# A change to a kernel

A Trainium2 kernel in Tile. Each change is traced through the code before it is run; then its result is given, and at the end why.

## The kernel

This version passes the check below.

~~~python
from contextlib import ExitStack
import concourse.bass as bass
import concourse.tile as tile
from concourse import mybir
from concourse.bass import ts
from concourse.masks import make_identity
from concourse._compat import with_exitstack
F32 = mybir.dt.float32
F32R = mybir.dt.float32r
AF = mybir.ActivationFunctionType
ALU = mybir.AluOpType
AX = mybir.AxisListType
PSUM = bass.MemoryType.PSUM
P = 128
LN_EPS = 1e-5
Q_EPS = 1e-6
CLAMP_LO = 1e-8
CLAMP_HI = 1.0 - 1e-8
@with_exitstack
def kernel_body(
    ctx: ExitStack,
    tc: tile.TileContext,
    x: bass.AP,
    gru_wT: bass.AP,
    gru_b: bass.AP,
    fus_wT: bass.AP,
    fus_b: bass.AP,
    gamma: bass.AP,
    beta: bass.AP,
    fc_wT: bass.AP,
    ffn_ln_w: bass.AP,
    ffn_ln_b: bass.AP,
    proj_wT: bass.AP,
    out: bass.AP,
):
    nc = tc.nc
    B, S, H = x.shape
    L = gru_wT.shape[0]
    F = fc_wT.shape[1]
    NC_ = H // P
    NT = S // P
    NF = F // P
    NQ = F // 512
    NP_ = NF // NC_
    const = ctx.enter_context(tc.tile_pool(name="const", bufs=1))
    small = ctx.enter_context(tc.tile_pool(name="small", bufs=8))
    wpool = ctx.enter_context(tc.tile_pool(name="wts", bufs=1))
    hp = ctx.enter_context(tc.tile_pool(name="h", bufs=6))
    dram = ctx.enter_context(tc.tile_pool(name="x1", bufs=1, space=bass.MemoryType.DRAM))
    rec = ExitStack()
    ctx.push(rec)
    fusp = rec.enter_context(tc.tile_pool(name="fus", bufs=1))
    tokp = rec.enter_context(tc.tile_pool(name="tok", bufs=11))
    xsp = rec.enter_context(tc.tile_pool(name="xs", bufs=9))
    stgp = rec.enter_context(tc.tile_pool(name="stg", bufs=4))
    x1 = [[dram.tile([P, H], F32, tag=f"x1_{b}_{t}", name=f"x1_{b}_{t}") for t in range(NT)] for b in range(B)]
    gw = [wpool.tile([P, NC_, H], F32, tag=f"w{l}", name=f"gw{l}") for l in range(L)]
    xs = {}
    def load_x(use, b, t):
        xs[use, b, t] = xsp.tile([P, H], F32, tag="xs", name=f"x{use}_{b}_{t}")
        nc.sync.dma_start(out=xs[use, b, t], in_=x[b, ts(t, P), :])
    def load_gw(l):
        nc.scalar.dma_start(out=gw[l], in_=gru_wT[l].rearrange("(c p) h -> p c h", p=P))
    gb = const.tile([P, L, NC_], F32, name="gb")
    gam = const.tile([P, NC_], F32, name="gam")
    bet = const.tile([P, NC_], F32, name="bet")
    fb = const.tile([P, H], F32, name="fb")
    lnw = const.tile([P, NF], F32, name="lnw")
    lnb = const.tile([P, NF], F32, name="lnb")
    for t in range(NT):
        load_x("n", 0, t)
    load_gw(0)
    nc.scalar.dma_start(out=gb, in_=gru_b)
    nc.scalar.dma_start(out=gam, in_=gamma)
    nc.scalar.dma_start(out=bet, in_=beta)
    for t in range(NT):
        load_x("n", 1, t)
    fw = fusp.tile([P, 2 * NC_, H], F32, name="fw")
    nc.scalar.dma_start(out=fb, in_=fus_b.broadcast_to([P, H]))
    nc.scalar.dma_start(out=fw, in_=fus_wT.rearrange("(c p) h -> p c h", p=P))
    for l in range(1, L):
        load_gw(l)
    nc.scalar.dma_start(out=lnw, in_=ffn_ln_w)
    nc.scalar.dma_start(out=lnb, in_=ffn_ln_b)
    ident = const.tile([P, P], F32, name="ident")
    make_identity(nc, ident)
    ones = const.tile([P, P], F32, name="ones")
    nc.vector.memset(ones, 1.0)
    mhalf = const.tile([P, 1], F32, name="mhalf")
    nc.vector.memset(mhalf, -0.5)
    ngb = const.tile([P, L, NC_], F32, name="ngb")
    def stats(parts, name, rs=None):
        st = small.tile([P, NQ, 6], F32, tag="st", name=f"st_{name}")
        for i, p in enumerate(parts):
            nc.vector.bn_stats(st[:, i, :], p)
        mv = small.tile([P, 2], F32, tag="mv", name=f"mv_{name}")
        nc.vector.bn_aggr(mv, st[:, : len(parts), :].rearrange("p n s -> p (n s)"))
        ve = small.tile([P, 1], F32, tag="ve", name=f"ve_{name}")
        nc.vector.tensor_scalar(ve, mv[:, 1:2], LN_EPS, None, ALU.add)
        if rs is None:
            rs = small.tile([P, 1], F32, tag="rs", name=f"rs_{name}")
        nc.gpsimd.tensor_tensor(rs, ve, mhalf, ALU.pow)
        return mv[:, 0:1], rs
    def normalise(dst, src, mu_rs):
        nc.vector.tensor_scalar(dst, src, mu_rs[0], mu_rs[1], ALU.subtract, ALU.mult)
    def ternary(dst, w, hi_lo):
        nc.vector.tensor_scalar(dst, w, hi_lo[1], None, ALU.is_lt)
        nc.vector.scalar_tensor_tensor(dst, w, hi_lo[0], dst.bitcast(F32), ALU.is_gt, ALU.subtract)
    def fc_part(i):
        return fc_wT[ts(i % NC_, P), ts(i // NC_, 512)]
    def proj_part(i):
        return proj_wT[ts(i, P), :]
    NW = NQ * NC_
    fcq, pwq = [], []
    with rec, tc.manual_schedule():
        zp = rec.enter_context(tc.tile_pool(name="z", bufs=14))
        gp = rec.enter_context(tc.tile_pool(name="gate", bufs=3))
        ps_u = rec.enter_context(tc.tile_pool(name="ps_u", bufs=3, space=PSUM))
        ps_t = rec.enter_context(tc.tile_pool(name="ps_t", bufs=3, space=PSUM))
        ps_f = rec.enter_context(tc.tile_pool(name="ps_f", bufs=2, space=PSUM))
        nc.vector.tensor_scalar(ngb, gb, -1.0, None, ALU.mult)
        now = [0]
        state = {}
        xT = {}
        rsv = {}
        turns, backs = [], []
        class Tokens(list):
            def append(self, tile_):
                super().append(tile_)
                self.at = now[0] + 2
        def ready(at):
            if isinstance(at, Tokens):
                return len(at) == NT and at.at <= now[0]
            return at <= now[0]
        def shares(cap_t, cap_b):
            mid, last = [], []
            for q, cap in ((turns, cap_t), (backs, cap_b)):
                for _ in range(cap):
                    if not q or not ready(q[0][0]):
                        break
                    m, e = q.pop(0)[1]()
                    if m is not None:
                        mid.append(m)
                    last.append(e)
            return mid, last
        def tokens(source, tok, rs, name):
            def go():
                src = source()
                mu, r = stats([src], name, rs)
                if tok is None:
                    return None, lambda: None
                nmr = small.tile([P, 1], F32, tag="nmr", name=f"nmr_{name}")
                def mid():
                    nc.vector.scalar_tensor_tensor(nmr, mu, -1.0, r, ALU.mult, ALU.mult)
                def last():
                    tile_ = tokp.tile([P, H], F32, tag="tok", name=f"tok_{name}")
                    nc.scalar.activation(tile_, src, AF.Identity, bias=nmr, scale=r)
                    tok.append(tile_)
                return mid, last
            return go
        def turned(zs, t, name):
            def source():
                pt = ps_t.tile([P, H], F32, tag="pt", name=f"pt_{name}")
                for c in range(NC_):
                    nc.tensor.transpose(pt[:, ts(c, P)], zs[c][:, ts(t, P)], ident)
                return pt
            return source
        def back(toks, dst, c, affine, name):
            def go():
                pf = ps_f.tile([P, S], F32, tag="pf", name=f"pf_{name}")
                for t in range(NT):
                    nc.tensor.transpose(pf[:, ts(t, P)], toks[t][:, ts(c, P)], ident)
                def last():
                    if affine:
                        nc.scalar.activation(
                            dst()[:, c, :], pf, AF.Identity,
                            bias=bet[:, c : c + 1], scale=gam[:, c : c + 1],
                        )
                    else:
                        nc.scalar.copy(dst()[:, c, :], pf)
                return None, last
            return go
        def norm(s, zs, tag):
            toks, at = Tokens(), now[0]
            def dst():
                if s not in state:
                    state[s] = hp.tile([P, NC_, S], F32, tag="h", name=f"h_{s[0]}{s[1]}")
                return state[s]
            for t in range(NT):
                turns.append([at + 1, tokens(turned(zs, t, f"{tag}_{t}"), toks, None, f"{tag}_{t}")])
            for c in range(NC_):
                backs.append([toks, back(toks, dst, c, True, f"{tag}_{c}")])
        def norm_last(s, tag):
            rsv[s] = small.tile([P, NT], F32, tag="rsv", name=f"rsv_{tag}")
            zs = [state[s][:, c, :] for c in range(NC_)]
            for t in range(NT):
                turns.append([now[0] + 1, tokens(turned(zs, t, f"{tag}_{t}"), None, rsv[s][:, t : t + 1], f"{tag}_{t}")])
        def norm_x(b, at, gap):
            toks = Tokens()
            def dst():
                if b not in xT:
                    xT[b] = hp.tile([P, NC_, S], F32, tag="h", name=f"xT_{b}")
                return xT[b]
            for t in range(NT):
                xturns.append([at + gap * t, tokens(lambda t=t: xs["n", b, t], toks, None, f"x{b}_{t}")])
            for c in range(NC_):
                xbacks.append([toks, back(toks, dst, c, False, f"x{b}_{c}")])
        xturns, xbacks = [], []
        def x_shares():
            mid, last = [], []
            for q in (xturns, xbacks):
                if q and ready(q[0][0]):
                    m, e = q.pop(0)[1]()
                    if m is not None:
                        mid.append(m)
                    last.append(e)
            return mid, last
        extra = []
        def slot(work=None, cap_t=1, cap_b=1):
            end = work() if work is not None else None
            mid, last = shares(cap_t, cap_b)
            m, e = x_shares()
            if end is not None:
                end(mid + m)
            else:
                for f in mid + m:
                    f()
            for f in last + e:
                f()
            if extra and extra[0][0] <= now[0]:
                extra.pop(0)[1]()
            now[0] += 1
        def gates(h, l, o, name, scans):
            def work():
                u = ps_u.tile([P, S], F32, tag="u", name=f"u_{name}")
                for c in range(NC_):
                    nc.tensor.matmul(
                        u, lhsT=gw[l][:, c, ts(o, P)], rhs=h[:, c, :],
                        start=(c == 0), stop=(c == NC_ - 1),
                    )
                z = zp.tile([P, S], F32, tag="z", name=f"z_{name}")
                t = gp.tile([P, S], F32, tag="t", name=f"t_{name}")
                a = gp.tile([P, S], F32, tag="a", name=f"a_{name}")
                nc.scalar.activation(a, u, AF.Sigmoid, bias=ngb[:, l, o : o + 1], scale=-1.0)
                nc.scalar.activation(z, u, AF.Sigmoid, bias=gb[:, l, o : o + 1])
                nc.scalar.activation(t, u, AF.Tanh, bias=gb[:, l, o : o + 1])
                def end(mid):
                    nc.vector.tensor_scalar(a, a, CLAMP_HI, CLAMP_LO, ALU.min, ALU.max)
                    nc.vector.tensor_tensor(z, z, t, ALU.mult)
                    for f in mid:
                        f()
                    scans(a, z)
                return end
            return work
        def scan(dst, a, z, backward):
            d = slice(None, None, -1) if backward else slice(None)
            nc.vector.tensor_tensor_scan(dst[:, d], a[:, d], z[:, d], 0.0, ALU.mult, ALU.add)
        def first_layer(b):
            zf, zb = [], []
            h = xT[b]
            for o in range(NC_):
                def scans(a, z, o=o):
                    f = zp.tile([P, S], F32, tag="z", name=f"zf_{b}_{o}")
                    scan(f, a, z, False)
                    scan(z, a, z, True)
                    zf.append(f)
                    zb.append(z)
                slot(gates(h, 0, o, f"{b}_0_{o}", scans))
            state[b, 0] = xT.pop(b)
            now[0] -= 1
            norm((b, 0), zf, f"{b}0_0")
            norm((b, 1), zb, f"{b}1_0")
            now[0] += 1
        def layer(s, l):
            zs = []
            h = state[s]
            for o in range(NC_):
                def scans(a, z, o=o):
                    scan(z, a, z, s[1] == 1)
                    zs.append(z)
                    if l < L - 1:
                        nc.vector.tensor_tensor(z, z, h[:, o, :], ALU.add)
                    elif o == NC_ - 1:
                        for c in range(NC_):
                            nc.vector.tensor_tensor(h[:, c, :], zs[c], h[:, c, :], ALU.add)
                slot(gates(h, l, o, f"{s[0]}{s[1]}_{l}_{o}", scans))
            now[0] -= 1
            if l < L - 1:
                norm(s, zs, f"{s[0]}{s[1]}_{l}")
            else:
                norm_last(s, f"{s[0]}{s[1]}_{l}")
            now[0] += 1
        def fusion(b):
            hs = [state.pop((b, 0)), state.pop((b, 1))]
            rs = [rsv.pop((b, 0)), rsv.pop((b, 1))]
            for t in range(NT):
                def work(t=t):
                    xt = xs["f", b, t]
                    nc.vector.tensor_tensor(xt, xt, fb, ALU.add)
                    pus = []
                    for d in range(2):
                        pu = ps_u.tile([P, H], F32, tag="u", name=f"pu_{b}_{t}_{d}")
                        for c in range(NC_):
                            nc.tensor.matmul(
                                pu, lhsT=hs[d][:, c, ts(t, P)], rhs=fw[:, d * NC_ + c, :],
                                start=(c == 0), stop=(c == NC_ - 1),
                            )
                        pus.append(pu)
                    def end(mid):
                        for f in mid:
                            f()
                        for d in range(2):
                            nc.vector.scalar_tensor_tensor(
                                xt, pus[d], rs[d][:, t : t + 1], xt, ALU.mult, ALU.add
                            )
                        nc.sync.dma_start(out=x1[b][t], in_=xt)
                    return end
                slot(work, 2, 2)
        def settle(*keys):
            while any(k not in state for k in keys) or turns or backs:
                slot(None, 2, 2)
        sums = {n: const.tile([P, NW], F32, name=f"sums_{n}") for n in ("fc", "pw")}
        limits = {}
        def staged(part, i, name):
            w = stgp.tile([P, 512], F32, tag="stg", name=f"{name}_{i}")
            nc.sync.dma_start(out=w, in_=part(i))
            return w
        def absolute(part, i, name):
            w = staged(part, i, f"{name}a")
            nc.scalar.activation(w, w, AF.Abs, accum_out=sums[name][:, i : i + 1])
        def threshold(name):
            tot = const.tile([P, 1], F32, name=f"tot_{name}")
            nc.vector.tensor_reduce(tot, sums[name], AX.X, ALU.add)
            pth = ps_u.tile([P, 512], F32, tag="u", name=f"pth_{name}")
            nc.tensor.matmul(pth[:, 0:1], lhsT=ones, rhs=tot, start=True, stop=True)
            absmean = const.tile([P, 1], F32, name=f"absmean_{name}")
            nc.vector.tensor_scalar(absmean, pth[:, 0:1], 1.0 / (H * F), Q_EPS, ALU.mult, ALU.add)
            hi = const.tile([P, 1], F32, name=f"hi_{name}")
            nc.vector.tensor_scalar(hi, absmean, 0.5, None, ALU.mult)
            lo = const.tile([P, 1], F32, name=f"lo_{name}")
            nc.vector.tensor_scalar(lo, absmean, -0.5, None, ALU.mult)
            limits[name] = (hi, lo)
        def quantised(made, part, i, name, new):
            if i % NC_ == 0:
                made.append(new(i // NC_))
            w = staged(part, i, f"{name}b")
            ternary(made[-1][:, i % NC_, :], w, limits[name])
        def new_fc(i):
            return wpool.tile([P, NC_, 512], F32R, tag=f"w{i}", name=f"fcq{i}")
        def new_pw(i):
            return hp.tile([P, NP_, 512], F32R, tag="h", name=f"pwq{i}")
        def fold_fusion():
            pb = ps_u.tile([P, H], F32, tag="u", name="pb")
            for k in range(2 * NC_):
                c = k % NC_
                nc.tensor.matmul(
                    pb, lhsT=bet[:, c : c + 1].broadcast_to([P, P]), rhs=fw[:, k, :],
                    start=(k == 0), stop=(k == 2 * NC_ - 1),
                )
            nc.vector.tensor_tensor(fb, pb, fb, ALU.add)
            for k in range(2 * NC_):
                c = k % NC_
                nc.vector.tensor_scalar(fw[:, k, :], fw[:, k, :], gam[:, c : c + 1], None, ALU.mult)
            for d in range(2):
                pm = ps_u.tile([P, H], F32, tag="u", name=f"pm_{d}")
                for c in range(NC_):
                    nc.tensor.matmul(
                        pm, lhsT=ones, rhs=fw[:, d * NC_ + c, :], start=(c == 0), stop=(c == NC_ - 1),
                    )
                for c in range(NC_):
                    w = fw[:, d * NC_ + c, :]
                    nc.vector.scalar_tensor_tensor(w, pm, -1.0 / H, w, ALU.mult, ALU.add)
        def load_pair(use, b):
            for t in range(NT):
                load_x(use, b, t)
        norm_x(0, 0, 0)
        norm_x(1, 0, 0)
        while len(xbacks) > NC_:
            slot()
        first_layer(0)
        while xbacks:
            slot()
        first_layer(1)
        fold_fusion()
        settle((0, 0), (0, 1), (1, 0), (1, 1))
        for b in range(0, B, 2):
            last_pair = b + 2 == B
            if b == 0:
                for name, part in (("fc", fc_part), ("pw", proj_part)):
                    for i in range(NW):
                        extra.append([0, lambda n=name, p=part, i=i: absolute(p, i, n)])
                    extra.append([0, lambda n=name: threshold(n)])
            if last_pair:
                at = now[0]
                for i in range(NW):
                    extra.append([at + 16 * (i // NC_), lambda i=i: quantised(fcq, fc_part, i, "fc", new_fc)])
                for i in range(2 * NC_):
                    extra.insert((i // NC_ + 1) * 2 * NC_ - NC_ + i % NC_, [at, lambda i=i: quantised(pwq, proj_part, i, "pw", new_pw)])
            for l in range(1, L):
                for s in ((b, 0), (b, 1), (b + 1, 0), (b + 1, 1)):
                    if l == L - 1 and not last_pair and s[1] == 0:
                        norm_x(s[0] + 2, now[0], 1)
                    if l == L - 2 and not last_pair and s[1] == 1:
                        load_pair("n", s[0] + 2)
                    layer(s, l)
            load_pair("f", b)
            if not last_pair:
                first_layer(b + 2)
            else:
                settle()
            load_pair("f", b + 1)
            fusion(b)
            if not last_pair:
                first_layer(b + 3)
            fusion(b + 1)
        while extra:
            extra.pop(0)[1]()
        for i in range(2 * NC_, NW):
            quantised(pwq, proj_part, i, "pw", new_pw)
    xpool = ctx.enter_context(tc.tile_pool(name="xres", bufs=3))
    pwp = ctx.enter_context(tc.tile_pool(name="rows", bufs=1))
    xres = {}
    tokp = ctx.enter_context(tc.tile_pool(name="ytok", bufs=4))
    ypool = ctx.enter_context(tc.tile_pool(name="y", bufs=2))
    gpool = ctx.enter_context(tc.tile_pool(name="g", bufs=2))
    accp = ctx.enter_context(tc.tile_pool(name="acc", bufs=1))
    ps_h = ctx.enter_context(tc.tile_pool(name="ps_h", bufs=2, space=PSUM))
    ps_x = ctx.enter_context(tc.tile_pool(name="ps_x", bufs=2, space=PSUM))
    ps_o = ctx.enter_context(tc.tile_pool(name="ps_o", bufs=1, space=PSUM))
    parts = []
    for v, name in ((lnw, "lnw"), (lnb, "lnb")):
        hi = const.tile([P, NF], F32R, name=f"{name}_hi")
        lo = const.tile([P, NF], F32R, name=f"{name}_lo")
        nc.vector.tensor_copy(hi, v)
        nc.vector.tensor_tensor(lo, v, hi.bitcast(F32), ALU.subtract)
        parts.append((hi, lo))
    def block_in(b):
        xres[b] = xpool.tile([P, NT, H], F32, tag="x1", name=f"xr{b}")
        for t in range(NT):
            nc.sync.dma_start(out=xres[b][:, t, :], in_=x1[b][t])
        srcs = [xres[b][:, t, :] for t in range(NT)]
        found = [stats([s], f"y{b}_{t}") for t, s in enumerate(srcs)]
        toks = []
        for t in range(NT):
            tok = tokp.tile([P, H], F32, tag="tok", name=f"ytok_{b}_{t}")
            normalise(tok, srcs[t], found[t])
            toks.append(tok)
        hi = ypool.tile([P, NC_, S], F32R, tag="yhi", name=f"yhi_{b}")
        lo = ypool.tile([P, NC_, S], F32R, tag="ylo", name=f"ylo_{b}")
        for c in range(NC_):
            px = ps_x.tile([P, S], F32, tag="px", name=f"py_{b}_{c}")
            for t in range(NT):
                nc.tensor.transpose(px[:, ts(t, P)], toks[t][:, ts(c, P)], ident)
            nc.scalar.copy(hi[:, c, :], px)
            nc.vector.tensor_tensor(lo[:, c, :], px, hi.bitcast(F32)[:, c, :], ALU.subtract)
        return hi, lo
    ys = {0: block_in(0), 1: block_in(1)}
    rows = []
    for (hi, lo), name in zip(parts, ("c1", "c2")):
        pc = ps_x.tile([P, H], F32, tag="px", name=f"p_{name}")
        for k in range(NF):
            for i, part in enumerate((hi, lo)):
                nc.tensor.matmul(
                    pc, lhsT=part[:, k : k + 1].broadcast_to([P, P]), rhs=pwq[k // NP_][:, k % NP_, :],
                    start=(k == 0 and i == 0), stop=(k == NF - 1 and i == 1),
                )
        row = pwp.tile([P, H], F32, tag=name, name=name)
        nc.scalar.copy(row, pc)
        rows.append(row)
    c1, c2 = rows
    def ffn(b):
        yhi, ylo = ys.pop(b)
        for t in range(NT):
            xt = xres[b][:, t, :]
            nc.gpsimd.tensor_tensor(xt, xt, c2, ALU.add)
        po = [ps_o.tile([P, H], F32, tag=f"po{t}", name=f"po_{b}_{t}") for t in range(NT)]
        acc = accp.tile([P, S], F32, tag="acc", name=f"acc_{b}")
        acc2 = accp.tile([P, S], F32, tag="acc2", name=f"acc2_{b}")
        def fc(k):
            ph = ps_h.tile([P, S], F32, tag="ph", name=f"ph_{b}_{k}")
            for c in range(NC_):
                w = fcq[k // NP_][:, c, ts(k % NP_, P)]
                nc.tensor.matmul(ph, lhsT=w, rhs=yhi[:, c, :], start=(c == 0), stop=False)
                nc.tensor.matmul(ph, lhsT=w, rhs=ylo[:, c, :], start=False, stop=(c == NC_ - 1))
            g = gpool.tile([P, S], F32, tag="g", name=f"g_{b}_{k}")
            nc.scalar.activation(g, ph, AF.Gelu)
            ghi = gpool.tile([P, S], F32R, tag="ghi", name=f"ghi_{b}_{k}")
            nc.scalar.activation(ghi, g, AF.Copy, scale=lnw[:, k : k + 1])
            sq = gpool.tile([P, S], F32, tag="sq", name=f"sq_{b}_{k}")
            nc.scalar.activation(sq, g, AF.Square)
            glo = gpool.tile([P, S], F32R, tag="glo", name=f"glo_{b}_{k}")
            nc.vector.scalar_tensor_tensor(
                glo, g, lnw[:, k : k + 1], ghi.bitcast(F32), ALU.mult, ALU.subtract
            )
            return g, sq, ghi, glo
        prev = None
        for k in range(NF + 1):
            cur = fc(k) if k < NF else None
            if prev is not None:
                g, sq, ghi, glo = prev
                kp = k - 1
                for t in range(NT):
                    for i, part in enumerate((ghi, glo)):
                        nc.tensor.matmul(
                            po[t], lhsT=part[:, ts(t, P)], rhs=pwq[kp // NP_][:, kp % NP_, :],
                            start=(kp == 0 and i == 0), stop=(kp == NF - 1 and i == 1),
                        )
                if kp == 0:
                    first = (g, sq)
                elif kp == 1:
                    nc.vector.tensor_tensor(acc, first[0], g, ALU.add)
                    nc.vector.tensor_tensor(acc2, first[1], sq, ALU.add)
                else:
                    nc.vector.tensor_tensor(acc, acc, g, ALU.add)
                    nc.vector.tensor_tensor(acc2, acc2, sq, ALU.add)
            prev = cur
        pst = ps_x.tile([P, 512], F32, tag="px", name=f"pst_{b}")
        for t in range(NT):
            for i, v in enumerate((acc, acc2)):
                nc.tensor.matmul(
                    pst[:, 2 * t + i : 2 * t + i + 1], lhsT=v[:, ts(t, P)], rhs=ones[:, 0:1],
                    start=True, stop=True,
                )
        sums = small.tile([P, NT, 2], F32, tag="sums", name=f"sums_{b}")
        nc.vector.tensor_scalar(
            sums, pst[:, 0 : 2 * NT].rearrange("p (t i) -> p t i", i=2), 1.0 / F, None, ALU.mult
        )
        nmu = small.tile([P, NT], F32, tag="nmu", name=f"nmu_{b}")
        nc.vector.tensor_scalar(nmu, sums[:, :, 0], -1.0, None, ALU.mult)
        var = small.tile([P, NT], F32, tag="var", name=f"var_{b}")
        nc.vector.tensor_tensor(var, nmu, sums[:, :, 0], ALU.mult)
        nc.vector.tensor_tensor(var, var, sums[:, :, 1], ALU.add)
        nc.vector.tensor_scalar(var, var, 0.0, LN_EPS, ALU.max, ALU.add)
        rsg = small.tile([P, NT], F32, tag="rsg", name=f"rsg_{b}")
        nc.gpsimd.tensor_tensor(rsg, var, mhalf.broadcast_to([P, NT]), ALU.pow)
        for t in range(NT):
            xt = xres[b][:, t, :]
            cen = gpool.tile([P, H], F32, tag="sq", name=f"cen_{b}_{t}")
            nc.vector.scalar_tensor_tensor(cen, c1, nmu[:, t : t + 1], po[t], ALU.mult, ALU.add)
            nc.vector.scalar_tensor_tensor(xt, cen, rsg[:, t : t + 1], xt, ALU.mult, ALU.add)
            nc.sync.dma_start(out=out[b, ts(t, P), :], in_=xt)
    for b in range(B):
        ffn(b)
        if b + 2 < B:
            ys[b + 2] = block_in(b + 2)
def kernel(**inputs):
    import numpy as _np
    import concourse.bacc as _bacc
    import concourse.tile as _tile
    from concourse.bass_utils import run_bass_kernel_spmd as _run
    L = 4
    def cols(v):
        return v.reshape(-1, P).T
    x = _np.asarray(inputs["x"])
    cond = _np.asarray(inputs["cond_1024"])[:L]
    laid = {
        "x": x,
        "gru_wT": _np.asarray(inputs["ctx_1024"])[:L].transpose(0, 2, 1),
        "gru_b": cond.reshape(L, -1, P).transpose(2, 0, 1),
        "fus_wT": _np.asarray(inputs["L0_xcond_fusion_W"]).T,
        "fus_b": _np.asarray(inputs["L0_xcond_fusion_b"]).reshape(1, -1),
        "gamma": cols(_np.asarray(inputs["L0_xcond_ln_gamma"])),
        "beta": cols(_np.asarray(inputs["L0_xcond_ln_beta"])),
        "fc_wT": _np.asarray(inputs["L0_ffn_W_fc"]).T,
        "ffn_ln_w": cols(_np.asarray(inputs["L0_ffn_ln_w"])),
        "ffn_ln_b": cols(_np.asarray(inputs["L0_ffn_ln_b"])),
        "proj_wT": _np.asarray(inputs["L0_ffn_W_proj"]).T,
    }
    nc = _bacc.Bacc("TRN2", target_bir_lowering=False, num_devices=1)
    arrays, args = {}, []
    for name, a in laid.items():
        a = _np.ascontiguousarray(a)
        arrays[f"in_{name}_dram"] = a
        args.append(
            nc.dram_tensor(f"in_{name}_dram", a.shape, mybir.dt.from_np(a.dtype), kind="ExternalInput").ap()
        )
    args.append(nc.dram_tensor("out_0_dram", x.shape, F32, kind="ExternalOutput").ap())
    with _tile.TileContext(nc) as tc:
        kernel_body(tc, *args)
    r = _run(nc, [arrays], core_ids=[0])
    return r.results[0]["out_0_dram"]
~~~

## The check

Each version is built for the chip and then run in the instruction-level simulator with its race detector on. The run must end, and the outputs must be finite and agree with the reference within bounds. A version can fail by a data race, a semaphore race, a deadlock, NaN or inf, wrong values, a read of memory that it has not written, or a refusal by the build. The simulator fills memory that was never written with NaN and refuses most reads of bytes that still belong to an earlier tile. Tile gives a tile its slot at its first write; tiles of one tag take their slots in the order in which the code first writes them, while other ready work may be reordered; a deadlock over slots is found when the kernel is built.

## Change 1, to the kernel above

~~~diff
--- before.py
+++ after.py
@@ -113,7 +113,7 @@
     NW = NQ * NC_
     fcq, pwq = [], []
     with rec, tc.manual_schedule():
-        zp = rec.enter_context(tc.tile_pool(name="z", bufs=14))
+        zp = rec.enter_context(tc.tile_pool(name="z", bufs=18))
         gp = rec.enter_context(tc.tile_pool(name="gate", bufs=3))
         ps_u = rec.enter_context(tc.tile_pool(name="ps_u", bufs=3, space=PSUM))
         ps_t = rec.enter_context(tc.tile_pool(name="ps_t", bufs=3, space=PSUM))
@@ -138,11 +138,22 @@
                 for _ in range(cap):
                     if not q or not ready(q[0][0]):
                         break
-                    m, e = q.pop(0)[1]()
-                    if m is not None:
-                        mid.append(m)
-                    last.append(e)
+                    take(q, mid, last)
             return mid, last
+        left = {}
+        def queue(q, key, at, go):
+            left[key] = left.get(key, 0) + 1
+            q.append((at, key, go))
+        def take(q, mid, last):
+            _, key, go = q.pop(0)
+            left[key] -= 1
+            m, e = go()
+            if m is not None:
+                mid.append(m)
+            last.append(e)
+        def need(*keys):
+            while any(left.get(k) for k in keys):
+                slot(None, 2, 2)
         def tokens(source, tok, rs, name):
             def go():
                 src = source()
@@ -187,14 +198,14 @@
                     state[s] = hp.tile([P, NC_, S], F32, tag="h", name=f"h_{s[0]}{s[1]}")
                 return state[s]
             for t in range(NT):
-                turns.append([at + 1, tokens(turned(zs, t, f"{tag}_{t}"), toks, None, f"{tag}_{t}")])
+                queue(turns, s, at + 1, tokens(turned(zs, t, f"{tag}_{t}"), toks, None, f"{tag}_{t}"))
             for c in range(NC_):
-                backs.append([toks, back(toks, dst, c, True, f"{tag}_{c}")])
+                queue(backs, s, toks, back(toks, dst, c, True, f"{tag}_{c}"))
         def norm_last(s, tag):
             rsv[s] = small.tile([P, NT], F32, tag="rsv", name=f"rsv_{tag}")
             zs = [state[s][:, c, :] for c in range(NC_)]
             for t in range(NT):
-                turns.append([now[0] + 1, tokens(turned(zs, t, f"{tag}_{t}"), None, rsv[s][:, t : t + 1], f"{tag}_{t}")])
+                queue(turns, s, now[0] + 1, tokens(turned(zs, t, f"{tag}_{t}"), None, rsv[s][:, t : t + 1], f"{tag}_{t}"))
         def norm_x(b, at, gap):
             toks = Tokens()
             def dst():
@@ -202,18 +213,15 @@
                     xT[b] = hp.tile([P, NC_, S], F32, tag="h", name=f"xT_{b}")
                 return xT[b]
             for t in range(NT):
-                xturns.append([at + gap * t, tokens(lambda t=t: xs["n", b, t], toks, None, f"x{b}_{t}")])
+                queue(xturns, b, at + gap * t, tokens(lambda t=t: xs["n", b, t], toks, None, f"x{b}_{t}"))
             for c in range(NC_):
-                xbacks.append([toks, back(toks, dst, c, False, f"x{b}_{c}")])
+                queue(xbacks, b, toks, back(toks, dst, c, False, f"x{b}_{c}"))
         xturns, xbacks = [], []
         def x_shares():
             mid, last = [], []
             for q in (xturns, xbacks):
                 if q and ready(q[0][0]):
-                    m, e = q.pop(0)[1]()
-                    if m is not None:
-                        mid.append(m)
-                    last.append(e)
+                    take(q, mid, last)
             return mid, last
         extra = []
         def slot(work=None, cap_t=1, cap_b=1):
@@ -227,8 +235,8 @@
                     f()
             for f in last + e:
                 f()
-            if extra and extra[0][0] <= now[0]:
-                extra.pop(0)[1]()
+            if extra:
+                extra.pop(0)()
             now[0] += 1
         def gates(h, l, o, name, scans):
             def work():
@@ -256,6 +264,7 @@
             d = slice(None, None, -1) if backward else slice(None)
             nc.vector.tensor_tensor_scan(dst[:, d], a[:, d], z[:, d], 0.0, ALU.mult, ALU.add)
         def first_layer(b):
+            need(b)
             zf, zb = [], []
             h = xT[b]
             for o in range(NC_):
@@ -272,6 +281,7 @@
             norm((b, 1), zb, f"{b}1_0")
             now[0] += 1
         def layer(s, l):
+            need(s)
             zs = []
             h = state[s]
             for o in range(NC_):
@@ -291,6 +301,7 @@
                 norm_last(s, f"{s[0]}{s[1]}_{l}")
             now[0] += 1
         def fusion(b):
+            need((b, 0), (b, 1))
             hs = [state.pop((b, 0)), state.pop((b, 1))]
             rs = [rsv.pop((b, 0)), rsv.pop((b, 1))]
             for t in range(NT):
@@ -316,9 +327,6 @@
                         nc.sync.dma_start(out=x1[b][t], in_=xt)
                     return end
                 slot(work, 2, 2)
-        def settle(*keys):
-            while any(k not in state for k in keys) or turns or backs:
-                slot(None, 2, 2)
         sums = {n: const.tile([P, NW], F32, name=f"sums_{n}") for n in ("fc", "pw")}
         limits = {}
         def staged(part, i, name):
@@ -373,48 +381,45 @@
         def load_pair(use, b):
             for t in range(NT):
                 load_x(use, b, t)
+        def freed(l):
+            for i in range(l * NC_, (l + 1) * NC_):
+                extra.append(lambda i=i: quantised(fcq, fc_part, i, "fc", new_fc))
+            if l < 2:
+                for i in range(l * NC_, (l + 1) * NC_):
+                    extra.append(lambda i=i: quantised(pwq, proj_part, i, "pw", new_pw))
         norm_x(0, 0, 0)
         norm_x(1, 0, 0)
-        while len(xbacks) > NC_:
-            slot()
         first_layer(0)
-        while xbacks:
-            slot()
         first_layer(1)
         fold_fusion()
-        settle((0, 0), (0, 1), (1, 0), (1, 1))
         for b in range(0, B, 2):
             last_pair = b + 2 == B
             if b == 0:
                 for name, part in (("fc", fc_part), ("pw", proj_part)):
                     for i in range(NW):
-                        extra.append([0, lambda n=name, p=part, i=i: absolute(p, i, n)])
-                    extra.append([0, lambda n=name: threshold(n)])
-            if last_pair:
-                at = now[0]
-                for i in range(NW):
-                    extra.append([at + 16 * (i // NC_), lambda i=i: quantised(fcq, fc_part, i, "fc", new_fc)])
-                for i in range(2 * NC_):
-                    extra.insert((i // NC_ + 1) * 2 * NC_ - NC_ + i % NC_, [at, lambda i=i: quantised(pwq, proj_part, i, "pw", new_pw)])
+                        extra.append(lambda n=name, p=part, i=i: absolute(p, i, n))
+                    extra.append(lambda n=name: threshold(n))
             for l in range(1, L):
+                if last_pair:
+                    freed(l - 1)
                 for s in ((b, 0), (b, 1), (b + 1, 0), (b + 1, 1)):
                     if l == L - 1 and not last_pair and s[1] == 0:
                         norm_x(s[0] + 2, now[0], 1)
                     if l == L - 2 and not last_pair and s[1] == 1:
                         load_pair("n", s[0] + 2)
                     layer(s, l)
+            if last_pair:
+                freed(L - 1)
             load_pair("f", b)
             if not last_pair:
                 first_layer(b + 2)
-            else:
-                settle()
             load_pair("f", b + 1)
             fusion(b)
             if not last_pair:
                 first_layer(b + 3)
             fusion(b + 1)
         while extra:
-            extra.pop(0)[1]()
+            extra.pop(0)()
         for i in range(2 * NC_, NW):
             quantised(pwq, proj_part, i, "pw", new_pw)
     xpool = ctx.enter_context(tc.tile_pool(name="xres", bufs=3))
~~~

### Trace

1. Hunks in order.
 - `zp` grows from 14 to 18 slots of tag `z`.
 - `take`, `queue`, `left` and `need` are added; queue entries become `(at, key, go)`.
 - `norm`, `norm_last` and `norm_x` enqueue through `queue`, keyed by `s` or by `b`.
 - `x_shares` uses `take`.
 - `extra` loses its time stamps.
 - `first_layer`, `layer` and `fusion` call `need`.
 - `settle` is removed, with its call after `fold_fusion()` and the one in the last pair, as are the two `xbacks` loops.
 - `freed(l)` queues the quantising per layer.
 - Tags touched include `z`, `tok` (11), `h` (6), `xs` (9), `w0..w3`, `stg`; PSUM `pt` (3), `pf` (2), `u` (3).

2. Sizes. `inputs` shapes are not printed, but the pools fix them. `ps_h` 2 + `ps_x` 2 + NT tags `po` fill 8 banks with NT=4, S=512. The 16-slot stride `16 * (i // NC_)` over four sequences gives NC_=4. Tags `w{i}` match L=4, NQ=4, so NW=16. B must be at least 4: with B=2 the old `extra.insert` would put `pw` quantising ahead of its `threshold`.

3. Space. In KiB per partition: wts 32, h 48, fus 16, tok 22, xs 18, stg 8, z 36, gate 12, const about 4, small about 3. That is near 199 of the roughly 208 the Trainium skill gives as usable. No refusal here.

4. Do keys collide or counts miss? `norm_x` uses an int, the rest use tuples, and `left[key]` falls in `take` at the pop. Each popped item emits its PE work in `go()` and its ACT work in the same slot, before `need` can return. Readers therefore follow their writers in code order. Closed by `left[key] -= 1` and `for f in last + e: f()`.

5. Start-up by slot number.
 - x0 turns run in slots 0-3, x1 turns in 4-7.
 - `self.at = now[0] + 2` makes x0 backs ready at 5, so they take 5-8. `need(0)` ends with now=9.
 - `first_layer(0)` takes 9-12, with x1 backs in 9-12, so `need(1)` adds nothing.
 - `first_layer(1)` takes 13-16, with turns of (0,0) in the same slots.
 - Up to here the schedule equals the old one. z tiles reach 15, under 18.

6. After `fold_fusion`, `need((0,0))` runs slots with caps 2,2.
 - Slot 17: turns (0,1)_0,1.
 - Slot 18: turns (0,1)_2,3 and backs (0,0)_0,1.
 - Slot 19: turns (1,0)_0,1 and backs (0,0)_2,3.
 - It ends at now=20, leaving six turns queued: (1,0)_2,3 and (1,1)_0..3. The removed `settle` used to empty both queues here.

7. Does the backlog shrink? Each layer call takes 4 slots and adds 4 turns; caps 1,1 remove 4. Slots 20-25 finish the old six, so the turns of layer 1 (0,0) run in 26-29 instead of 24-27. The two-slot lag stays. Backs of (0,0) run in 32-35, of (0,1) in 36-39, and so on, each just before its layer, so `need` never adds another slot. Layer 3 begins at slot 52.

8. Layer 2 then gives:
 - turns (0,1) 46-49, (1,0) 50-53, (1,1) 54-57;
 - backs (0,1) 52-55, (1,0) 56-59, (1,1) 60-63.

 At slot 52 `norm_x(s[0] + 2, now[0], 1)` adds x2 turns in 52-55. Its backs are ready at 57 and take 57-60.

9. Do the 11 `tok` slots suffice? A token is released after the fourth back of its group, since each back reads all four tokens.
 - Entering 52: (0,1) 4, (1,0) 2, total 6.
 - 52: (1,0)_2, x_0, total 8. 53: (1,0)_3, x_1, total 10.
 - 54: (1,1)_0 makes 11. The `pf` copy follows, then x_2 is a twelfth.

 That twelfth waits for back (0,1)_3 in slot 55. Its `pf` is free because the slot-53 copy precedes x_2 on ACT, so PE reaches that back and frees four. This is only a stall: total 8 after x_2.
 - 55: (1,1)_1, x_3, total 10. 56: (1,1)_2, total 11.
 - 57: (1,1)_3 is a twelfth again, with (1,0) 4, (1,1) 3 and x 4 held.

10. Can slot 57 be released? `for f in last + e` puts the token activation first on ACT, then the copy of `pf` (1,0)_1, then the copy of `pf` x_0.
 - PE in slot 57 fills both `pf` buffers, because `x_shares` adds its back in the same slot.
 - In slot 58 PE needs a third `pf` for back (1,0)_2. It waits for an ACT copy that stands behind the blocked token.
 - The token needs (1,0) released, by back (1,0)_3 in slot 59, or x released, by slot 60. Both lie behind slot 58 on PE.

 The Trainium skill's PSUM page calls ScalarE's queue strict FIFO and the TensorE page keeps MATMULs in program order, so with the instructions issued in code order neither engine steps past its blocked one. This is a cycle: ACT token, PE back, `pf`, ACT copy.

11. Does the cycle exist before the change? Drained by `settle`, the turns of (1,1) ran two slots earlier relative to layer 3. In the same numbering they were 52-55, with backs (1,0) in 53-56. The twelfth token was x_3 in slot 55, behind that slot's `pf` copy, and back (1,0)_3 in 56 found a free `pf`. So that version only stalled, and the lag is what closes the loop. The one escape would be the builder moving the copies ahead of the token. The code is under `tc.manual_schedule()`, whose body is not printed; its name and the hand-placed `mid`/`last` lists indicate code order.

12. Remaining places.
 - `freed(l - 1)` queues `fcq` on tag `w{l-1}` after every use of `gw[l-1]` has been emitted.
 - The first two `pwq` tiles take the two spare `h` slots beside four states.
 - 34 absolute and threshold entries fit in the first pair's 48 layer slots, so `limits` exist before `quantised`.
 - `fusion` waits for the `rsv` turns through `need`.

 No value fault is found.

13. Weighing: data order holds wherever instructions can run. The slot cycle at slot 57 is met on code order in the first pair's last layer, and should be found when the kernel is built. The forecast is a deadlock over `tok` and `pf`. The doubt is whether the scheduler reorders ACT work.

Verdict before the run: it deadlocks (chance of passing: 17 in 100).

### Result

The version deadlocked.

~~~text
DeadlockException: Deadlock detected!
Tile xf_1_1_2841 (needed by I-2842, InstDMACopy from kernel.py::61) is waiting for a slot of tag 'xs' of pool 'xs' (bufs=9); all of that tag's slots are held by xf_0_0_2713, xf_0_1_2715, xf_0_2_2717, xf_0_3_2719, xf_1_0_2839, xn_3_0_1859, xn_3_1_1861, xn_3_2_1863, xn_3_3_1865.
Tile tok_11_2_3_2312 (needed by I-2313, InstActivation from kernel.py::168) is waiting for a slot of tag 'tok' of pool 'tok' (bufs=11); all of that tag's slots are held by tok_10_2_0_1984, tok_10_2_1_2032, tok_10_2_2_2079, tok_10_2_3_2128, tok_11_2_0_2177, tok_11_2_1_2230, tok_11_2_2_2270, tok_x2_0_2082, tok_x2_1_2131, tok_x2_2_2180, tok_x2_3_2233.
Tile pf_10_2_2_2340 (needed by I-2341, InstMatmult from kernel.py::183) is waiting for a slot of tag 'pf' of pool 'ps_f' (bufs=2); all of that tag's slots are held by pf_10_2_1_2298, pf_x2_0_2303.
If the tiles on a line above must be live at the same time, raise bufs= for their tag or give some of them another tag.
  line 583, in kernel: with _tile.TileContext(nc) as tc:
~~~

## Trying a fix

Step 10 found this: tok_11_2_3 is its blocked twelfth token in slot 57, pf_10_2_2 its third pf, behind pf_10_2_1 and pf_x2_0. xf_1_1 waits only for x3 tokens behind the blocked ACT token. One more tok slot breaks the cycle and keeps the lag.

~~~diff
--- before.py
+++ after.py
@@ -51,5 +51,5 @@
     ctx.push(rec)
     fusp = rec.enter_context(tc.tile_pool(name="fus", bufs=1))
-    tokp = rec.enter_context(tc.tile_pool(name="tok", bufs=11))
+    tokp = rec.enter_context(tc.tile_pool(name="tok", bufs=12))
     xsp = rec.enter_context(tc.tile_pool(name="xs", bufs=9))
     stgp = rec.enter_context(tc.tile_pool(name="stg", bufs=4))
~~~

Twelve slots hold the peaks of slots 54 and 57 exactly: 4, 2, 3 and 3 tokens, then 4, 4 and 4. Slot 60 needs nine, and the x3 tokens then free xs for xf_1_1. The slot adds 2 KiB, about 201 of roughly 208. The first_layer(2) and first_layer(3) handover peaks at 16 z tiles of 18 and six h tiles. The remaining risk is an unseen fault in the last pair. Chance of passing: 87 in 100.

The patched version passed the check.

The pass confirms that one more `tok` slot cures the fault; the patched version was not run on a chip. It adds no order and keeps the change whole, at the cost of 2 KiB a partition and with no spare `tok` slot at the peak. Two forecast counts are wrong: "4, 2, 3 and 3" should be 4, 4, 1 and 3, and "16 z tiles" is too many: that handover reaches 8.

## Why change 1 failed

A token's activation may wait for a slot only if the transposes that free one can run without anything later on ScalarE. Under `tc.manual_schedule()` the builder kept code order on ScalarE and TensorE, so neither can step round the wait. Before the change `settle` emptied both queues, so the token over the limit came in slot 55, and back (1,0)_3 in 56 found a free `pf`. With `bufs=12` no token waits on later PE work.

On a chip. The build stops while the instructions are being ordered, so no program exists and nothing reaches a chip.

The trace in hindsight. Step 10 decided it, on the count of step 9, and both hold when recounted. Step 2 inferred the shapes, and the names in the message bear out NT=4 and a batch index of 3. Step 11 leaned on `tc.manual_schedule()`, whose body is not printed; the deadlock shows that the builder did not move the copies ahead of the token. The trace named no second fault, and the patched version passed with none showing.

To carry over. When a change removes a drain such as `settle` between software-pipelined stages, recount the live tiles of each tag slot by slot. Then see whether any tile over `bufs` sits, in its engine's order, ahead of the copies that the releasing work needs; here the first, in slot 54, only stalled, and the second, in slot 57, closed the cycle.
